# A change to a kernel

A Trainium2 kernel in raw Bass. Each change is traced through the code before it is run; then its result is given, and at the end why.

## The inputs

From the reference program:

~~~python
kernel_name = 'mk_sandwich_d2_jaxref_r4_47f5c3'
~~~

The reference program's inputs, by name, type and shape:

~~~text
L0_attn_x: float32 [8, 1024, 256]
L0_attn_W_qkv: float32 [256, 768]
L0_attn_b_qkv: float32 [768]
L0_attn_W_proj: float32 [256, 256]
L0_attn_b_proj: float32 [256]
L0_ffn_weight: float32 [256, 256]
L0_ffn_disha: float32 [64, 256]
L1_attn_ln1_g: float32 [256]
L1_attn_ln1_b: float32 [256]
L1_attn_Wq: float32 [256, 1024]
L1_attn_Wk: float32 [256, 1024]
L1_attn_Wv: float32 [256, 1024]
L1_attn_Wo: float32 [1024, 256]
L1_attn_ln2_g: float32 [256]
L1_attn_ln2_b: float32 [256]
L1_attn_Wf1: float32 [256, 1024]
L1_attn_Wf2: float32 [1024, 256]
L1_ffn_Wg: float32 [256, 8]
L1_ffn_W1: float32 [8, 256, 1024]
L1_ffn_b1: float32 [8, 1024]
L1_ffn_W2: float32 [8, 1024, 256]
L1_ffn_b2: float32 [8, 256]
~~~

## The kernel

This version passes the check below. Parts that the changes do not touch are left out, as marked.

~~~python
from contextlib import ExitStack
import concourse.bass as bass
from concourse import mybir
F32 = mybir.dt.float32
BF16 = mybir.dt.bfloat16
F32R = mybir.dt.float32r
I32 = mybir.dt.int32
U32 = mybir.dt.uint32
ALU = mybir.AluOpType
ACT = mybir.ActivationFunctionType
AX = mybir.AxisListType
P = 128
B, T, D = 8, 1024, 256
N = B * T
# ... lines 15 to 17 left out
HALF = 512
EPS = 1e-5
EPS_DEN = 1e-6
NEG = -1e30
# ... lines 22 to 28 left out
H1, DH1 = 16, 64
# ... lines 30 to 32 left out
G4 = 4
SUP = T // (G4 * P)
DV = DH1 + 1
E, HE = 8, 1024
CAP = -(-N * 2 * 105 // (E * 100))
CT = -(-CAP // P)
SLOTS = E * CT * P
# ... lines 40 to 45 left out
        self.evacuated = [sem(f"{name}_evacuated{s}") for s in range(slots)]
    def slot(self, u):
        return u % self.slots
# ... lines 49 to 52 left out
    def wait_evacuated(self, eng, b, u):
        eng.wait_ge(self.evacuated[u % self.slots], b * self.per + self.start + u // self.slots + 1)
# ... lines 55 to 59 left out
class Chain:
    def __init__(self, sem, name, per):
        self.sem, self.per, self.at = sem(name), per, 0
    def link(self, eng, b, ins):
        self.at += 1
        ins.then_inc(self.sem, 1)
        eng.wait_ge(self.sem, b * self.per + self.at)
    def mark(self, ins):
        self.at += 1
        ins.then_inc(self.sem, 1)
    def wait(self, eng, b):
        eng.wait_ge(self.sem, b * self.per + self.at)
    def done(self):
        assert self.at == self.per, (self.sem.name, self.at)
# ... lines 74 to 77 left out
def build(nc, x, W_qkv, b_qkv, W_proj, b_proj, weight, disha, g1, be1, Wq, Wk, Wv, Wo, g2, be2,
          Wf1, Wf2, Wg, W1, b1, W2, b2, out):
    x_rows = x.rearrange("b t d -> (b t) d")
# ... lines 81 to 94 stand in the diff
            constants(nc, ident, ident_bf, minus_half)
# ... lines 96 to 110 stand in the diff
        with nc.Block() as block:
            @block.gpsimd
            def _(pool):
                nc.gpsimd.memset(ident[:, :], 0.0).then_inc(made, 1)
                nc.gpsimd.memset(ident_bf[:, :], 0.0).then_inc(made, 1)
                nc.gpsimd.memset(minus_half[:, :], -0.5).then_inc(made, 1)
                pool.wait_ge(made, 3)
                for m in (ident, ident_bf):
                    nc.gpsimd.affine_select(out=m[:, :], in_=m[:, :], compare_op=ALU.not_equal,
                                            fill=1.0, base=0, pattern=[[-1, P]],
                                            channel_multiplier=1).then_inc(made, 1)
                pool.wait_ge(made, 5)
class LayerNorm:
    def __init__(self, nc, ctx, sem, name, n, calls, minus_half, on_act=False):
        self.nc, self.n, self.calls, self.minus_half = nc, n, calls, minus_half
# ... lines 126 to 186 left out
def softmax_layer(nc, ident, minus_half, x_rows, W_qkv, b_qkv, W_proj, b_proj, weight,
# ... lines 188 to 203 left out
    with ExitStack() as ctx:
        def sb(name, shape, dt=F32):
            return ctx.enter_context(nc.sbuf_tensor(name, shape, dt))
        def sem(name):
            return ctx.enter_context(nc.semaphore(name))
        psum_r = ctx.enter_context(nc.psum_tensor("a_scores", [P, 3, 2, HALF], F32))
        psum_o = ctx.enter_context(nc.psum_tensor("a_out", [P, HALF], F32))
        psum_g = ctx.enter_context(nc.psum_tensor("a_general", [P, HALF], F32))
# ... lines 212 to 225 left out
        one = sb("one", [P, 1])
# ... lines 227 to 240 left out
        made = sem("a_masks_made")
# ... lines 242 to 295 left out
            def _(pool):
                nc.gpsimd.memset(mask[:, :], 0.0).then_inc(made, 1)
                pool.wait_ge(made, 1)
                nc.gpsimd.affine_select(out=mask[:, HALF - P:HALF], in_=mask[:, HALF - P:HALF],
                                        compare_op=ALU.is_ge, fill=NEG, base=0, pattern=[[-1, P]],
                                        channel_multiplier=1).then_inc(made, 1)
                pool.wait_ge(made, 2)
                for h2 in range(2):
                    rows = slice(64 * h2 + 32, 64 * h2 + 64)
                    nc.gpsimd.memset(k_st[rows, :, :].bitcast(F32), 1.0).then_inc(made, 1)
                    pool.wait_ge(made, 3 + h2)
            @block.tensor
            def _(pe):
                pe.wait_ge(load, 16 * (8 + 8 * HB))
                for c in range(CD):
                    for o in range(CD):
                        last = nc.tensor.transpose(psum_r[:, 0, c, o * P:(o + 1) * P],
                                                   weight_sb[:, o, c * P:(c + 1) * P], ident[:, :])
                last.then_inc(turned, 1)
# ... lines 315 to 362 left out
        G = Ring(sem, "a_general", 1, PER_G)
        R = Ring(sem, "a_scores", 3, PER_R)
# ... lines 365 to 397 left out
        with nc.Block() as block:
# ... lines 399 to 767 left out
            def _(dve):
# ... lines 769 to 839 left out
                        G.wait_evacuated(dve, r, U["P", tiles[-1] // 2])
# ... lines 841 to 910 left out
                def after(b):
# ... lines 912 to 917 left out
                    for call in range(3):
                        for i in range(4):
                            tail_statistics(b, b, GU_AFTER, call, (2 * i, 2 * i + 1))
# ... lines 921 to 927 stand in the diff
    assert SUP == 2
    NGR = B * SUP
    NCH = G4 * NG
    NQK = 2 * NP
# ... lines 932 to 951 left out
    with ExitStack() as ctx:
        def sb(name, shape, dt=F32):
            return ctx.enter_context(nc.sbuf_tensor(name, shape, dt))
        def sem(name):
            return ctx.enter_context(nc.semaphore(name))
        R = 3
        psum_g = ctx.enter_context(nc.psum_tensor("l_general", [P, R, HALF], F32))
        psum_a = ctx.enter_context(nc.psum_tensor("l_scores", [P, 2, HALF], F32))
        psum_n = ctx.enter_context(nc.psum_tensor("l_num", [P, 2, HALF], F32))
        psum_u = ctx.enter_context(nc.psum_tensor("l_update", [P, HALF], F32))
# ... lines 962 to 965 left out
        wg = sb("l_wg", [P, CD, E])
        affine = sb("l_affine", [P, CD, 4])
        keep = sb("l_keep", [P, P], BF16)
# ... lines 969 to 974 stand in the diff
        kT = sb("l_kT", [P, NP, HALF])
        kt = sb("l_k", [P, G4, E1])
        v_aug = sb("l_v", [P, G4, H1, DV])
        state = sb("l_state", [P, NP, 2 * DV])
        scores = sb("l_scores_kept", [P, 2, 2, 4, P])
        den = sb("l_den", [P, 2, 4])
# ... lines 981 to 983 left out
# ... lines 984 to 989 stand in the diff
# ... lines 990 to 996 left out
        with nc.Block() as block:
            @block.gpsimd
            def _(pool):
                nc.gpsimd.memset(keep[:, :], 1.0).then_inc(made, 1)
                pool.wait_ge(made, 1)
                nc.gpsimd.affine_select(out=keep[:, :], in_=keep[:, :], compare_op=ALU.is_ge,
# ... lines 1003 to 1009 stand in the diff
                dve.wait_ge(filled, 1)
        G = Ring(sem, "l_general", R, N_ALL)
        A = Ring(sem, "l_scores", 2, NCH)
        NUM = Ring(sem, "l_num", 2, NCH)
        UP = Ring(sem, "l_update", 1, NCH)
# ... lines 1015 to 1022 stand in the diff
# ... lines 1023 to 1029 left out
        den_chain = Chain(sem, "l_den_chain", 2 * NCH)
# ... lines 1031 to 1036 left out
        def group_view(dram):
            return dram.rearrange("(g j p) d -> g p j d", p=P, j=G4)
        def of_group(view, g):
            return view[bass.ds(g, 1), :, :, :].rearrange("a p j d -> p (a j) d")
# ... lines 1041 to 1046 left out
        with nc.Block() as block:
            @block.sync
            def _(sp):
# ... lines 1050 to 1056 stand in the diff
                                 w.rearrange("(c p) n -> p c n", p=P)).then_inc(raw_loaded[n], 16)
                    if n == 0:
                        for k, vec in enumerate((g1, be1, g2, be2)):
                            sp.dma_start(affine[:, :, k], vec.rearrange("(c p) -> p c", p=P),
                                         allow_slow_non_contiguous=True).then_inc(raw_loaded[0], 16)
                for dst, w in ((wo, Wo), (wf1, Wf1), (wf2, Wf2), (wg, Wg)):
                    sp.dma_start(dst[:, :, :], w.rearrange("(c p) n -> p c n", p=P)).then_inc(load, 16)
# ... lines 1064 to 1083 stand in the diff
                    for c in range(CD):
# ... lines 1085 to 1128 left out
                def split_product(out, lhs, rhs):
                    terms = [(c, a, b) for c in range(CD)
                             for a, b in (("hi", "hi"), ("hi", "lo"), ("lo", "hi"))]
                    for k, (c, a, b) in enumerate(terms):
# ... lines 1133 to 1138 stand in the diff
                def next_v(r, g, U):
                    pe.wait_ge(lo_ready, CD * g + CD)
                    for j in range(G4):
# ... lines 1142 to 1162 left out
                def group(g, b, s, U, first, last_group):
# ... lines 1164 to 1189 left out
                    for n in range(NCH):
# ... lines 1191 to 1197 left out
                        for p2 in range(2):
# ... lines 1199 to 1202 left out
                            for h2 in range(2):
                                h4 = 2 * p2 + h2
                                last = nc.tensor.matmul(
                                    psum_n[:, NUM.slot(n), h4 * DV:(h4 + 1) * DV],
                                    scores[:, d % 2, h2, p % 4, :], v_aug[:, j, 4 * g4 + h4, :],
# ... lines 1208 to 1213 stand in the diff
                                                    kt[:, j, p * P:(p + 1) * P],
                                                    v_aug[:, j, 2 * p:2 * p + 2, :],
                                                    start=True, stop=True)
                        last.then_inc(UP.full[0], 1)
# ... lines 1218 to 1244 left out
                turn_last(NGR - 1, NGR - 1, units_after)
# ... lines 1246 to 1251 stand in the diff
                    for c in range(CD):
# ... lines 1253 to 1260 left out
                        ins.then_inc(G.evacuated[G.slot(u)], 1)
                def first_norms(g, s, call, stored=None):
                    src, dst, ready = ((x2[:, s, :, :], a3[:, s, :, :], a3_ready),
# ... lines 1264 to 1270 stand in the diff
                def next_v(r, U):
# ... lines 1272 to 1278 left out
                def group(g, b, s, U, first, last_group):
# ... lines 1280 to 1289 left out
                    for i in range(8):
# ... lines 1291 to 1293 left out
                        nc.scalar.copy(kt[:, j, half * HALF:(half + 1) * HALF],
                                       psum_g[:, G.slot(u), :]).then_inc(G.evacuated[G.slot(u)], 1)
                    for i in range(8):
# ... lines 1297 to 1303 stand in the diff
                                       ).then_inc(G.evacuated[G.slot(u)], 1)
                    if not last_group:
# ... lines 1306 to 1321 left out
            def _(pool):
# ... lines 1323 to 1328 left out
                def last_norms(g, s):
                    ln3.power(pool, g, 0)
                    pool.wait_ge(a3_normed, g + 1)
# ... lines 1332 to 1343 stand in the diff
                        nc.gpsimd.memset(state[:, :, :], 0.0).then_inc(cleared, 1)
# ... lines 1345 to 1352 left out
                low_weights(1)
# ... lines 1354 to 1359 stand in the diff
                    if k < 2:
# ... lines 1361 to 1363 left out
                def first_norms(g, b, s, part):
                    call, k = part // 3, part % 3
                    if part == 0:
                        dve.wait_ge(x2_loaded[s], b * 16 + 16)
                        chain1.at = 0
                    elif part == 3:
                        dve.wait_ge(a3_ready, g + 1)
                    src = a3 if call else x2
                    piece(ln1, dve, g, call, chain1, lambda j: src[:, s, j, :], k)
# ... lines 1373 to 1386 left out
                def high(r, g, U):
# ... lines 1388 to 1392 left out
                    for c in range(CD):
                        dve.wait_ge(diff_ready, CD * g + c + 1)
                        nc.vector.scalar_tensor_tensor(out=nT1["hi"][:, c, :], in0=whole[:, c, :],
                                                       scalar=SPLIT, in1=diff[:, c, :], op0=ALU.mult,
                                                       op1=ALU.subtract).then_inc(hi_ready, 1)
                def keep_logits(r, g, U):
# ... lines 1399 to 1407 stand in the diff
# ... lines 1408 to 1412 left out
                def add_a3(g, s, u0):
                    for i in range(2):
                        G.wait_full(dve, g, u0 + i)
                        nc.vector.tensor_tensor(a3[:, s, 2 * i:2 * i + 2, :],
# ... lines 1417 to 1419 left out
# ... lines 1420 to 1425 stand in the diff
                            last_norms(g - 1, 1 - s, LAST_NORMS.index(i))
                        u = U["QK"] + i
# ... lines 1428 to 1436 left out
                    for n in range(NCH):
# ... lines 1438 to 1440 left out
                        if n % 2 == 0 and n // 2 + 1 < NCH // 2:
                            mask_scores(g, n // 2 + 1)
# ... lines 1443 to 1450 stand in the diff
                                "p (h d) -> p h d", d=DH1),
# ... lines 1452 to 1459 stand in the diff
                            st = state[rows, 2 * g4:2 * g4 + 2, cols]
# ... lines 1461 to 1473 stand in the diff
# ... lines 1474 to 1490 left out
# ... lines 1491 to 1632 stand in the diff
    sizes = [CT // 5 + (i < CT % 5) for i in range(5)]
    GROUPS = [(sum(sizes[:i]), n) for i, n in enumerate(sizes)]
    NGR = len(GROUPS)
    NQ = 2 * NGR
    NW = 2 * CD * HE // HALF
# ... lines 1638 to 1655 left out
    with ExitStack() as ctx:
        def sb(name, shape, dt=F32):
            return ctx.enter_context(nc.sbuf_tensor(name, shape, dt))
        def sem(name):
            return ctx.enter_context(nc.semaphore(name))
# ... lines 1661 to 1667 left out
        rows = sb("e_rows", [P, 4, D])
# ... lines 1669 to 1672 left out
        w1 = {part: w[part][:, :, 0:NW // 2, :].rearrange("p s (c a) n -> p s c (a n)", c=CD)
              for part in w}
        w2 = {part: w[part][:, :, NW // 2:NW, :].rearrange("p s k (a n) -> p s (k a) n", n=D)
              for part in w}
# ... lines 1677 to 1705 left out
        with nc.Block() as block:
# ... lines 1707 to 1842 left out
            def _(dve):
# ... lines 1844 to 1903 left out
# ... lines 1904 to 1910 stand in the diff
    with ExitStack() as ctx:
        def sb(name, shape, dt=F32):
# ... lines 1913 to 1918 stand in the diff
        gathered = [sem(f"f_gathered{i}") for i in range(R)]
        x3_loaded = [sem(f"f_x3_loaded{i}") for i in range(R)]
        stored = [sem(f"f_stored{i}") for i in range(R)]
# ... lines 1922 to 1924 left out
        xv = x3_dram.rearrange("(g j p) d -> g p j d", p=P, j=XG)
        ov = out_rows.rearrange("(g j p) d -> g p j d", p=P, j=XG)
        with nc.Block() as block:
            @block.gpsimd
            def _(pool):
                def gather(g):
                    if g >= R:
# ... lines 1932 to 1941 stand in the diff
                for g in range(NG):
                    if g + 2 < NG:
                        gather(g + 2)
                    ln.power(pool, 0, g)
            @block.sync
            def _(sp):
                for g in range(NG):
                    if g >= R:
                        sp.wait_ge(stored[g % R], 16 * (g // R))
# ... lines 1951 to 1956 stand in the diff
                for s in stored:
# ... lines 1958 to 1975 stand in the diff
                    ln.wait_power(dve, 0, g)
                    for j in range(XG):
                        last = ln.apply(j, y1[:, r, j, :], y1[:, r, j, :])
                    chain.link(dve, 0, last)
                    dve.wait_ge(x3_loaded[r], 16 * (g // R + 1))
                    nc.vector.tensor_tensor(x3[:, r, :, :], x3[:, r, :, :], y1[:, r, :, :],
                                            ALU.add).then_inc(out_ready, 1)
                chain.done()
# ... lines 1984 to 2002 left out
~~~

## The check

Each version is built for the chip and then run in the instruction-level simulator with its race detector on. The run must end, and the outputs must be finite and agree with the reference within bounds. A version can fail by a data race, a semaphore race, a deadlock, NaN or inf, wrong values, a read of memory that it has not written, or a refusal by the build. The simulator fills memory that was never written with NaN and refuses most reads of bytes that still belong to an earlier tile.

## Change 1, to the kernel above

~~~diff
--- before.py
+++ after.py
@@ -81,14 +81,15 @@
     out_rows = out.rearrange("b t d -> (b t) d")
     x2_dram = nc.dram_tensor("x2_scratch", (N, D), F32).ap()
     x3_dram = nc.dram_tensor("x3_scratch", (N, D), F32).ap()
-    xf_dram = nc.dram_tensor("xf_scratch", (N, D), F32).ap()
     rows_dram = nc.dram_tensor("expert_rows_scratch", (SLOTS, D), F32).ap()
     y_dram = nc.dram_tensor("expert_out_scratch", (SLOTS + P, D), F32).ap()
     with ExitStack() as whole:
         def sb(name, shape, dt=F32):
             return whole.enter_context(nc.sbuf_tensor(name, shape, dt))
         ident = sb("ident", [P, P])
-        logits = sb("logits", [P, N // P, E])
+        gap = sb("gap", [P, N // P])
+        kept = sb("kept", [P, 2, N // P], BF16)
+        place = sb("row_of", [P, 2, N // P], I32)
         minus_half = sb("minus_half", [P, TT])
         with ExitStack() as ctx:
             ident_bf = ctx.enter_context(nc.sbuf_tensor("ident_bf", [P, P], BF16))
@@ -96,15 +97,9 @@
             softmax_layer(nc, ident, minus_half, x_rows, W_qkv, b_qkv, W_proj, b_proj,
                           weight, disha, x2_dram, rows_dram, y_dram)
         linear_layer(nc, ident, minus_half, x2_dram, g1, be1, Wq, Wk, Wv, Wo, g2, be2, Wf1, Wf2, Wg,
-                     x3_dram, xf_dram, logits)
-        with ExitStack() as ctx:
-            w1 = ctx.enter_context(nc.sbuf_tensor("w_first", [P, N // P], F32))
-            w2 = ctx.enter_context(nc.sbuf_tensor("w_second", [P, N // P], F32))
-            from1 = ctx.enter_context(nc.sbuf_tensor("from_first", [P, N // P], I32))
-            from2 = ctx.enter_context(nc.sbuf_tensor("from_second", [P, N // P], I32))
-            routing(nc, logits, xf_dram, rows_dram, w1, w2, from1, from2)
-            experts(nc, ident, rows_dram, W1, b1, W2, b2, y_dram)
-            combine(nc, minus_half, y_dram, x3_dram, w1, w2, from1, from2, out_rows)
+                     x3_dram, rows_dram, gap, kept, place)
+        experts(nc, ident, rows_dram, W1, b1, W2, b2, y_dram)
+        combine(nc, minus_half, y_dram, x3_dram, gap, kept, place, out_rows)
 def constants(nc, ident, ident_bf, minus_half):
     with ExitStack() as ctx:
         made = ctx.enter_context(nc.semaphore("c_made"))
@@ -921,7 +916,7 @@
                         summed(ln_t, b, chain_t)
                 turns(dve, turn, before, after)
 def linear_layer(nc, ident, minus_half, x2_dram, g1, be1, Wq, Wk, Wv, Wo, g2, be2, Wf1, Wf2, Wg,
-                 x3_dram, xf_dram, logits):
+                 x3_dram, rows_dram, gap, kept, place):
     NP = H1 // 2
     NG = H1 // 4
     ME = E1 // P
@@ -969,6 +964,8 @@
         x2 = sb("l_x2", [P, 2, G4, D])
         a3 = sb("l_a3", [P, 2, G4, D])
         norm = sb("l_norm", [P, G4, D])
+        with nc.sbuf_tensor("l_rows", [P, G4, D], F32) as rows:
+            pass
         nT1 = {part: sb(f"l_nT1_{part}", [P, CD, HALF], F32R) for part in ("hi", "lo")}
         nT2 = sb("l_nT2", [P, CD, HALF])
         qT = sb("l_qT", [P, NP, HALF])
@@ -984,6 +981,21 @@
         ex = o[:, :, :].rearrange("p s (a n) -> p (s a) n", n=HALF)
         whole = ex[:, 0:CD, :]
         diff = scores[:, 0, :, :, :].rearrange("p c h q -> p c (h q)")
+        ones = sb("l_ones", [P, P], BF16)
+        index = sb("l_index", [P, E])
+        lg = sb("l_logits", [P, G4, E])
+        t0 = sb("l_route", [P, 2, G4, E])
+        left = t0[:, 1, :, :]
+        best = sb("l_best", [P, 2, G4])
+        which = sb("l_which", [P, 2, G4])
+        picked = sb("l_picked", [P, 2, G4, E], BF16)
+        both = sb("l_both", [P, G4, E], BF16)
+        base = sb("l_base", [P, E])
+        one = sb("l_one", [P, 1])
+        count = lg
+        row = sb("l_row", [P, 2, G4])
+        to = sb("l_to", [P, 2, G4], I32)
+        COUNTS = 320
         load = sem("l_weights_loaded")
         raw_loaded = [sem(f"l_raw_weights_loaded{n}") for n in range(3)]
         made = sem("l_mask_made")
@@ -1003,7 +1015,12 @@
                                         fill=0.0, base=0, pattern=[[1, P]],
                                         channel_multiplier=-1).then_inc(made, 1)
                 nc.gpsimd.memset(state[:, :, :], 0.0).then_inc(made, 1)
-                pool.wait_ge(made, 3)
+                nc.gpsimd.memset(ones[:, :], 1.0).then_inc(made, 1)
+                nc.gpsimd.memset(one[:, :], 1.0).then_inc(made, 1)
+                nc.gpsimd.memset(base[:, :], -1.0).then_inc(made, 1)
+                for e in range(E):
+                    nc.gpsimd.memset(index[:, e:e + 1], float(e - E)).then_inc(made, 1)
+                pool.wait_ge(made, 6 + E)
             @block.vector
             def _(dve):
                 nc.vector.memset(v_aug[:, :, :, DH1:DV], 1.0).then_inc(filled, 1)
@@ -1015,8 +1032,17 @@
         x2_loaded = [sem(f"l_x2_loaded{i}") for i in range(2)]
         x3_ready = sem("l_x3_ready")
         xf_ready = sem("l_xf_ready")
+        rows_ready = sem("l_rows_ready")
+        picked_ready = sem("l_picked_ready")
+        counted = sem("l_counted")
+        to_ready = sem("l_to_ready")
+        scatter_begun = sem("l_scatter_begun")
+        rows_gone = sem("l_rows_gone")
+        x2_read = sem("l_x2_read")
+        scattered = [sem(f"l_scattered{k}") for k in range(2)]
+        route_chain = Chain(sem, "l_route_chain", 18)
+        COUNT_AT = 8
         x3_stored = sem("l_x3_stored")
-        xf_stored = sem("l_xf_stored")
         a3_ready = sem("l_a3_ready")
         a3_normed = sem("l_a3_normed")
         norm1_ready = sem("l_norm1_ready")
@@ -1050,7 +1076,7 @@
                 for ring in (G, A, NUM, UP):
                     ring.begin(sp)
                 sp.sem_inc(cleared, 1)
-                x2v, x3v, xfv = group_view(x2_dram), group_view(x3_dram), group_view(xf_dram)
+                x2v, x3v = group_view(x2_dram), group_view(x3_dram)
                 sp.dma_start(x2[:, 0, :, :], of_group(x2v, 0)).then_inc(x2_loaded[0], 16)
                 for n, w in enumerate((Wv, Wq, Wk)):
                     sp.dma_start(raw[n].rearrange("p (c a) n -> p c (a n)", c=CD),
@@ -1064,20 +1090,19 @@
                 def store(g, s):
                     sp.wait_ge(x3_ready, g + 1)
                     sp.dma_start(of_group(x3v, g), x2[:, s, :, :]).then_inc(x3_stored, 16)
-                    sp.wait_ge(xf_ready, g + 1)
-                    sp.dma_start(of_group(xfv, g), norm[:, :, :]).then_inc(xf_stored, 16)
                 def group(g, b, s, U, first, last):
                     if first:
                         sp.dma_start(x2[:, 1, :, :], of_group(x2v, 1)).then_inc(x2_loaded[1], 16)
                         return
                     store(g - 1, 1 - s)
                     if not last:
+                        sp.wait_ge(xf_ready, g)
+                        sp.sem_inc(x2_read, 1)
                         sp.wait_ge(x3_stored, g * 16)
                         sp.dma_start(x2[:, 1 - s, :, :], of_group(x2v, g + 1)).then_inc(x2_loaded[1 - s], 16)
                 groups(sp, group)
                 store(NGR - 1, 1)
                 sp.wait_ge(x3_stored, NGR * 16)
-                sp.wait_ge(xf_stored, NGR * 16)
             @block.tensor
             def _(pe):
                 def turn(g, u0, norm):
@@ -1133,6 +1158,18 @@
                         last = nc.tensor.matmul(out, lhs(a, c), rhs(b, c), start=(k == 0),
                                                 stop=(k == len(terms) - 1))
                     return last
+                def counts(g):
+                    pe.wait_ge(picked_ready, g + 1)
+                    flat = both[:, :, :].rearrange("p t e -> p (t e)")
+                    at = lambda t: psum_u[:, COUNTS + t * E:COUNTS + (G4 + 1) * E]
+                    nc.tensor.matmul(psum_u[:, COUNTS:COUNTS + E], keep[:, :], flat[:, 0:E],
+                                     start=True, stop=True, skip_group_check=True)
+                    for d in range(1, G4 + 1):
+                        last = nc.tensor.matmul(at(d), ones[:, :], flat[:, 0:(G4 + 1 - d) * E],
+                                                start=(d == 1), stop=True, skip_group_check=True)
+                    return nc.tensor.matmul(psum_u[:, COUNTS + E:COUNTS + G4 * E], keep[:, :],
+                                            flat[:, E:G4 * E], start=False, stop=True,
+                                            skip_group_check=True)
                 def turn_next(r, g, U):
                     pe.wait_ge(norm1_ready, g + 1)
                     turn(r, U["T1"], norm)
@@ -1208,6 +1245,8 @@
                                     start=False, stop=True, skip_group_check=True)
                         last.then_inc(NUM.full[NUM.slot(n)], 1)
                         UP.wait_free(pe, g, n)
+                        if n == COUNT_AT and not first:
+                            counts(g - 1)
                         for p2 in range(2):
                             p = 2 * g4 + p2
                             last = nc.tensor.matmul(psum_u[:, p2 * 2 * DV:(p2 + 1) * 2 * DV],
@@ -1246,6 +1285,8 @@
                 for c in range(CD):
                     G.wait_evacuated(pe, NGR - 1, units_after["T3"] + c)
                 last_logits(NGR - 1, units_after)
+                UP.wait_evacuated(pe, NGR - 1, NCH - 1)
+                counts(NGR - 1).then_inc(counted, 1)
             @block.scalar
             def _(act):
                 def turned(r, u0, nT, n):
@@ -1264,7 +1305,7 @@
                                        (a3[:, s, :, :], norm, norm1_ready))[call]
                     ln1.wait_power(act, g, call)
                     if call == 1 and stored is not None:
-                        act.wait_ge(xf_stored, stored)
+                        act.wait_ge(rows_ready, stored)
                     for j in range(G4):
                         last = ln1.apply(j, dst[:, j, :], src[:, j, :])
                     last.then_inc(ready, 1)
@@ -1297,7 +1338,7 @@
                         u = U["O"] + i
                         j, half = i // 2, i % 2
                         if not last_group and i in (0, 4):
-                            first_norms(g + 1, 1 - s, i // 4, None if first else g * 16)
+                            first_norms(g + 1, 1 - s, i // 4, None if first else g)
                         G.wait_full(act, g, u)
                         nc.scalar.copy(oT[:, 4 * half:4 * half + 4, j * P:(j + 1) * P],
                                        psum_g[:, G.slot(u), :].rearrange("p (m q) -> p m q", m=4)
@@ -1332,12 +1373,34 @@
                     nc.gpsimd.tensor_tensor(x2[:, s, :, :], x2[:, s, :, :], a3[:, s, :, :],
                                             ALU.add).then_inc(x3_ready, 1)
                     ln3.power(pool, g, 1)
+                def keep_rows(g, r, U):
+                    for u in range(U["QK"] + NQK - R, U["QK"] + NQK):
+                        G.wait_evacuated(pool, r, u)
+                    pool.wait_ge(xf_ready, g + 1)
+                    nc.gpsimd.tensor_tensor(
+                        rows[:, :, :], norm[:, :, :], one[:, :].rearrange(
+                            "p (j d) -> p j d", j=1).broadcast_to([P, G4, D]), ALU.mult
+                        ).then_inc(rows_ready, 1)
+                def scatter(g, src):
+                    pool.wait_ge(to_ready, g + 1)
+                    pool.sem_inc(scatter_begun, 1)
+                    for j in range(G4):
+                        for k in range(2):
+                            nc.gpsimd.indirect_dma_start(
+                                out=rows_dram,
+                                out_offset=bass.IndirectOffsetOnAxis(ap=to[:, k, j:j + 1], axis=0),
+                                in_=src[:, j, :], in_offset=None,
+                                bounds_check=SLOTS - 1, oob_is_err=False).then_inc(scattered[k], 16)
                 def group(g, b, s, U, first, last_group):
                     if not first:
                         last_norms(g - 1, 1 - s)
+                        keep_rows(g - 1, g, U)
                     if not last_group:
                         for call in range(2):
                             ln1.power(pool, g + 1, call)
+                    if not first:
+                        scatter(g - 1, rows)
+                    if not last_group:
                         low(g + 1)
                     ln2.power(pool, g, 0)
                     if s == 1 and not last_group:
@@ -1354,6 +1417,9 @@
                 low_weights(2)
                 groups(pool, group)
                 last_norms(NGR - 1, 1)
+                scatter(NGR - 1, norm)
+                for k in range(2):
+                    pool.wait_ge(scattered[k], NGR * G4 * 16)
             @block.vector
             def _(dve):
                 def piece(ln, dve, g, call, chain, tile, k):
@@ -1399,9 +1465,77 @@
                     for i in range(2):
                         u = U["L"] + i
                         G.wait_full(dve, r, u)
-                        dst = logits[:, bass.ds(g * G4 + 2 * i, 2), :]
-                        nc.vector.tensor_copy(dst, psum_g[:, G.slot(u), 0:2 * E].rearrange(
-                            "p (j e) -> p j e", j=2)).then_inc(G.evacuated[G.slot(u)], 1)
+                        nc.vector.tensor_copy(lg[:, 2 * i:2 * i + 2, :],
+                                              psum_g[:, G.slot(u), 0:2 * E].rearrange(
+                                                  "p (j e) -> p j e", j=2)).then_inc(G.evacuated[G.slot(u)], 1)
+                    G.wait_evacuated(dve, r, U["L"] + 1)
+                def over(t):
+                    return t.rearrange("p (t a) -> p t a", a=1).broadcast_to([P, G4, E])
+                ids = index[:, :].rearrange("p (a e) -> p a e", a=1).broadcast_to([P, G4, E])
+                def choose(g, step):
+                    k, t = step // 6, t0[:, 0, :, :]
+                    src = left if k else lg
+                    if step == 0:
+                        route_chain.at = 0
+                    else:
+                        route_chain.wait(dve, g)
+                    if step % 6 == 0:
+                        ins = nc.vector.tensor_reduce(best[:, k, :], src[:, :, :], AX.X, ALU.max)
+                    elif step % 6 == 1:
+                        ins = nc.vector.tensor_tensor(t, src[:, :, :], over(best[:, k, :]), ALU.is_equal)
+                    elif step % 6 == 2:
+                        ins = nc.vector.tensor_tensor(t, t, ids, ALU.mult)
+                    elif step % 6 == 3:
+                        ins = nc.vector.tensor_reduce(which[:, k, :], t, AX.X, ALU.min)
+                    elif step % 6 == 4:
+                        ins = nc.vector.tensor_tensor(picked[:, k, :, :], ids, over(which[:, k, :]),
+                                                      ALU.is_equal)
+                    elif step == 5:
+                        ins = nc.vector.scalar_tensor_tensor(out=left[:, :, :], in0=picked[:, 0, :, :],
+                                                             scalar=NEG, in1=lg[:, :, :],
+                                                             op0=ALU.mult, op1=ALU.add)
+                    else:
+                        nc.vector.tensor_tensor(gap[:, bass.ds(g * G4, G4)], best[:, 1, :],
+                                                best[:, 0, :], ALU.subtract)
+                        nc.vector.tensor_tensor(both[:, :, :], picked[:, 0, :, :], picked[:, 1, :, :],
+                                                ALU.add).then_inc(picked_ready, 1)
+                        return
+                    route_chain.mark(ins)
+                def take_counts(g):
+                    seen = psum_u[:, COUNTS:COUNTS + (G4 + 1) * E].rearrange("p (t e) -> p t e", e=E)
+                    route_chain.at = 11
+                    route_chain.mark(nc.vector.tensor_tensor(
+                        count[:, :, :], seen[:, 0:G4, :],
+                        base[:, :].rearrange("p (a e) -> p a e", a=1).broadcast_to([P, G4, E]), ALU.add))
+                    route_chain.wait(dve, g)
+                    route_chain.mark(nc.vector.tensor_tensor(base[:, :], base[:, :], seen[:, G4, :], ALU.add))
+                def locate(g, step):
+                    route_chain.wait(dve, g)
+                    tiles = bass.ds(g * G4, G4)
+                    if step == 0:
+                        ins = nc.vector.tensor_tensor(
+                            t0[:, :, :, :], picked[:, :, :, :],
+                            count[:, :, :].rearrange("p (a t) e -> p a t e", a=1).broadcast_to(
+                                [P, 2, G4, E]), ALU.mult)
+                    elif step == 1:
+                        ins = nc.vector.tensor_reduce(row[:, :, :], t0[:, :, :, :], AX.X, ALU.add)
+                    elif step == 2:
+                        ins = nc.vector.tensor_scalar(kept[:, :, tiles], row[:, :, :], float(CAP), None,
+                                                      ALU.is_lt)
+                    elif step == 3:
+                        ins = nc.vector.scalar_tensor_tensor(out=row[:, :, :], in0=which[:, :, :],
+                                                             scalar=float(CT * P), in1=row[:, :, :],
+                                                             op0=ALU.mult, op1=ALU.add)
+                    elif step == 4:
+                        ins = nc.vector.tensor_tensor(row[:, :, :], row[:, :, :], kept[:, :, tiles],
+                                                      ALU.mult)
+                    else:
+                        nc.vector.tensor_scalar(place[:, :, tiles], row[:, :, :], float(SLOTS), None,
+                                                ALU.add)
+                        nc.vector.tensor_scalar(to[:, :, :], row[:, :, :], float(SLOTS), None,
+                                                ALU.add).then_inc(to_ready, 1)
+                        return
+                    route_chain.mark(ins)
                 def mask_scores(g, d):
                     for h2 in range(2):
                         A.wait_full(dve, g, 2 * d + h2)
@@ -1420,6 +1554,8 @@
                                                 ALU.add).then_inc(G.evacuated[G.slot(u0 + i)], 1)
                     for i in range(2):
                         G.wait_evacuated(dve, g, u0 + i)
+                CHOOSE = {n: (2 * n, 2 * n + 1) for n in range(6)}
+                LOCATE = {COUNT_AT + 1 + n: (2 * n, 2 * n + 1) for n in range(3)}
                 def group(g, b, s, U, first, last_group):
                     for i in range(NQK):
                         if not first and i in LAST_NORMS:
@@ -1443,8 +1579,13 @@
                         NUM.wait_full(dve, g, n)
                         num = psum_n[:, NUM.slot(n), 0:4 * DV].rearrange("p (h d) -> p h d", d=DV)
                         den_chain.at = 2 * n
-                        den_chain.link(dve, g, nc.vector.tensor_scalar(den[:, 0, :], num[:, :, DH1],
-                                                                       EPS_DEN, None, ALU.max))
+                        den_chain.mark(nc.vector.tensor_scalar(den[:, 0, :], num[:, :, DH1],
+                                                               EPS_DEN, None, ALU.max))
+                        if not first and n in LOCATE:
+                            locate(g - 1, LOCATE[n][0])
+                        den_chain.wait(dve, g)
+                        if not first and n in CHOOSE:
+                            choose(g - 1, CHOOSE[n][0])
                         den_chain.link(dve, g, nc.vector.reciprocal(den[:, 1, :], den[:, 0, :]))
                         nc.vector.tensor_tensor(
                             o[:, j % 2, g4 * 4 * DH1:(g4 + 1) * 4 * DH1].rearrange(
@@ -1452,8 +1593,14 @@
                             num[:, :, 0:DH1],
                             den[:, 1, :].rearrange("p (h a) -> p h a", a=1).broadcast_to([P, 4, DH1]),
                             ALU.mult).then_inc(NUM.evacuated[NUM.slot(n)], 1)
+                        if not first and n in CHOOSE:
+                            choose(g - 1, CHOOSE[n][1])
+                        if not first and n in LOCATE:
+                            locate(g - 1, LOCATE[n][1])
                         NUM.wait_evacuated(dve, g, n)
                         UP.wait_full(dve, g, n)
+                        if n == COUNT_AT and not first:
+                            take_counts(g - 1)
                         up = psum_u[:, 0:4 * DV].rearrange("p (a d) -> p a d", a=2)
                         for h2 in range(2):
                             rows, cols = slice(64 * h2, 64 * h2 + 64), slice(h2 * DV, h2 * DV + DV)
@@ -1461,13 +1608,17 @@
                             last = nc.vector.tensor_tensor(st, st, up[rows, :, cols], ALU.add)
                         last.then_inc(UP.evacuated[0], 1)
                     if not last_group:
+                        if not first:
+                            for k in range(2):
+                                dve.wait_ge(scattered[k], g * G4 * 16)
+                            dve.sem_inc(rows_gone, 1)
                         high(g, g + 1, U)
                     add_a3(g, s, U["W"])
                     chain2.at = 0
                     ln2.variance(dve, g, 0, chain2, lambda j: a3[:, s, j, :])
                     ln2.wait_power(dve, g, 0)
                     if not first:
-                        dve.wait_ge(xf_stored, g * 16)
+                        dve.wait_ge(rows_ready, g)
                     for j in range(G4):
                         last = ln2.apply(j, norm[:, j, :], a3[:, s, j, :])
                     last.then_inc(norm2_ready, 1)
@@ -1491,142 +1642,12 @@
                 for part in range(8):
                     last_norms(NGR - 1, 1, part)
                 keep_logits(NGR - 1, NGR - 1, units_after)
-def routing(nc, logits, xf_dram, rows_dram, w1, w2, from1, from2):
-    NT = N // P
-    with ExitStack() as ctx:
-        def sb(name, shape, dt=F32):
-            return ctx.enter_context(nc.sbuf_tensor(name, shape, dt))
-        def sem(name):
-            return ctx.enter_context(nc.semaphore(name))
-        psum = ctx.enter_context(nc.psum_tensor("r_psum", [P, 2, HALF], F32))
-        before = sb("r_before", [P, P])
-        ones = sb("r_ones", [P, P])
-        index = sb("r_index", [P, E])
-        best = [sb("r_best", [P, NT]), sb("r_second", [P, NT])]
-        place = [sb("r_place_first", [P, NT]), sb("r_place_second", [P, NT])]
-        picked = [sb("r_picked_first", [P, NT, E]), sb("r_picked_second", [P, NT, E])]
-        left = sb("r_left", [P, NT, E])
-        t0 = sb("r_t0", [P, NT, E])
-        both = sb("r_both", [P, NT, E])
-        count = [sb("r_count0", [P, NT, E]), sb("r_count1", [P, NT, E])]
-        kept = sb("r_kept", [P, NT])
-        row = sb("r_row", [P, NT])
-        gap = sb("r_gap", [P, NT])
-        gate = [sb("r_gate_first", [P, NT]), sb("r_gate_second", [P, NT])]
-        to = [sb("r_to_first", [P, NT], I32), sb("r_to_second", [P, NT], I32)]
-        XG = 4
-        xf = sb("r_xf", [P, 4, XG, D])
-        made = sem("r_made")
-        step = sem("r_step")
-        gap_ready = sem("r_gap_ready")
-        exp_ready = sem("r_exp_ready")
-        picked_ready = sem("r_picked_ready")
-        counted = sem("r_counted")
-        to_ready = sem("r_to_ready")
-        xf_loaded = [sem(f"r_xf_loaded{i}") for i in range(4)]
-        scattered = [sem(f"r_scattered{i}") for i in range(4)]
-        def spread(t):
-            return t[:, :].rearrange("p (t a) -> p t a", a=1).broadcast_to([P, NT, E])
-        with nc.Block() as block:
-            @block.gpsimd
-            def _(pool):
-                for e in range(E):
-                    nc.gpsimd.memset(index[:, e:e + 1], float(e - E)).then_inc(made, 1)
-                nc.gpsimd.memset(ones[:, :], 1.0).then_inc(made, 1)
-                nc.gpsimd.memset(before[:, :], 1.0).then_inc(made, 1)
-                pool.wait_ge(made, E + 2)
-                nc.gpsimd.affine_select(out=before[:, :], in_=before[:, :], compare_op=ALU.is_ge,
-                                        fill=0.0, base=-1, pattern=[[1, P]],
-                                        channel_multiplier=-1).then_inc(made, 1)
-                pool.wait_ge(made, E + 3)
-                pool.wait_ge(to_ready, 1)
-                for g in range(NT // XG):
-                    pool.wait_ge(xf_loaded[g % 4], 16 * (g // 4 + 1))
-                    for j in range(XG):
-                        for k in range(2):
-                            nc.gpsimd.indirect_dma_start(
-                                out=rows_dram,
-                                out_offset=bass.IndirectOffsetOnAxis(
-                                    ap=to[k][:, g * XG + j:g * XG + j + 1], axis=0),
-                                in_=xf[:, g % 4, j, :], in_offset=None,
-                                bounds_check=SLOTS - 1, oob_is_err=False
-                            ).then_inc(scattered[g % 4], 16)
-                for i in range(4):
-                    pool.wait_ge(scattered[i], 16 * 2 * XG * (NT // XG // 4))
-            @block.sync
-            def _(sp):
-                xv = xf_dram.rearrange("(g j p) d -> g p j d", p=P, j=XG)
-                for g in range(NT // XG):
-                    if g >= 4:
-                        sp.wait_ge(scattered[g % 4], 16 * 2 * XG * (g // 4))
-                    sp.dma_start(xf[:, g % 4, :, :], xv[g]).then_inc(xf_loaded[g % 4], 16)
-            @block.tensor
-            def _(pe):
-                pe.wait_ge(made, E + 3)
-                pe.wait_ge(picked_ready, 1)
-                sel = both[:, :, :].rearrange("p t e -> p (t e)")
-                nc.tensor.matmul(psum[:, 0, 0:NT * E], before[:, :], sel, start=True, stop=True)
-                nc.tensor.matmul(psum[:, 1, 0:NT * E], ones[:, :], sel, start=True,
-                                 stop=True).then_inc(counted, 1)
-            @block.scalar
-            def _(act):
-                act.wait_ge(gap_ready, 1)
-                nc.scalar.activation(gap[:, :], gap[:, :], ACT.Exp).then_inc(exp_ready, 1)
-            @block.vector
-            def _(dve):
-                at = [0]
-                def link(ins):
-                    at[0] += 1
-                    ins.then_inc(step, 1)
-                    dve.wait_ge(step, at[0])
-                idx = index[:, :].rearrange("p (a e) -> p a e", a=1).broadcast_to([P, NT, E])
-                dve.wait_ge(made, E)
-                src = logits
-                for k in range(2):
-                    link(nc.vector.tensor_reduce(best[k][:, :], src[:, :, :], AX.X, ALU.max))
-                    link(nc.vector.tensor_tensor(t0[:, :, :], src[:, :, :], spread(best[k]), ALU.is_equal))
-                    link(nc.vector.tensor_tensor(t0[:, :, :], t0[:, :, :], idx, ALU.mult))
-                    link(nc.vector.tensor_reduce(place[k][:, :], t0[:, :, :], AX.X, ALU.min))
-                    link(nc.vector.tensor_tensor(picked[k][:, :, :], idx, spread(place[k]), ALU.is_equal))
-                    if k == 0:
-                        link(nc.vector.scalar_tensor_tensor(out=left[:, :, :], in0=picked[0][:, :, :],
-                                                            scalar=NEG, in1=logits[:, :, :],
-                                                            op0=ALU.mult, op1=ALU.add))
-                        src = left
-                nc.vector.tensor_tensor(gap[:, :], best[1][:, :], best[0][:, :],
-                                        ALU.subtract).then_inc(gap_ready, 1)
-                nc.vector.tensor_tensor(both[:, :, :], picked[0][:, :, :], picked[1][:, :, :],
-                                        ALU.add).then_inc(picked_ready, 1)
+                for step in range(12):
+                    choose(NGR - 1, step)
                 dve.wait_ge(counted, 1)
-                total = psum[:, 1, 0:NT * E].rearrange("p (t e) -> p t e", e=E)
-                within = psum[:, 0, 0:NT * E].rearrange("p (t e) -> p t e", e=E)
-                nc.vector.memset(count[0][:, 0:1, :], 0.0)
-                link(nc.vector.tensor_copy(count[0][:, 1:NT, :], total[:, 0:NT - 1, :]))
-                a, d = 0, 1
-                while d < NT:
-                    nc.vector.tensor_copy(count[1 - a][:, 0:d, :], count[a][:, 0:d, :])
-                    link(nc.vector.tensor_tensor(count[1 - a][:, d:NT, :], count[a][:, d:NT, :],
-                                                 count[a][:, 0:NT - d, :], ALU.add))
-                    a, d = 1 - a, 2 * d
-                link(nc.vector.tensor_tensor(count[a][:, :, :], count[a][:, :, :], within, ALU.add))
-                dve.wait_ge(exp_ready, 1)
-                link(nc.vector.tensor_scalar(gate[1][:, :], gap[:, :], 1.0, None, ALU.add))
-                link(nc.vector.reciprocal(gate[0][:, :], gate[1][:, :]))
-                link(nc.vector.tensor_tensor(gate[1][:, :], gate[0][:, :], gap[:, :], ALU.mult))
-                for k, (w, source) in enumerate(((w1, from1), (w2, from2))):
-                    link(nc.vector.tensor_tensor(t0[:, :, :], picked[k][:, :, :], count[a][:, :, :],
-                                                 ALU.mult))
-                    link(nc.vector.tensor_reduce(row[:, :], t0[:, :, :], AX.X, ALU.add))
-                    link(nc.vector.tensor_scalar(kept[:, :], row[:, :], float(CAP), None, ALU.is_lt))
-                    link(nc.vector.scalar_tensor_tensor(out=row[:, :], in0=place[k][:, :],
-                                                        scalar=float(CT * P), in1=row[:, :],
-                                                        op0=ALU.mult, op1=ALU.add))
-                    link(nc.vector.tensor_tensor(row[:, :], row[:, :], kept[:, :], ALU.mult))
-                    nc.vector.tensor_scalar(source[:, :], row[:, :], float(SLOTS), None, ALU.add)
-                    ins = nc.vector.tensor_scalar(to[k][:, :], row[:, :], float(SLOTS), None, ALU.add)
-                    link(ins)
-                    link(nc.vector.tensor_tensor(w[:, :], gate[k][:, :], kept[:, :], ALU.mult))
-                dve.sem_inc(to_ready, 1)
+                take_counts(NGR - 1)
+                for step in range(6):
+                    locate(NGR - 1, step)
 def experts(nc, ident, rows_dram, W1, b1, W2, b2, y_dram):
     MH = HE // P
     TURN = E // 2
@@ -1904,7 +1925,7 @@
                 for k in range(NW):
                     low(0, None, k - NW, ("W", 0, k))
                 turns(dve, turn)
-def combine(nc, minus_half, y_dram, x3_dram, w1, w2, from1, from2, out_rows):
+def combine(nc, minus_half, y_dram, x3_dram, gap, kept, place, out_rows):
     XG = 4
     NG = N // P // XG
     R = 4
@@ -1913,6 +1934,10 @@
             return ctx.enter_context(nc.sbuf_tensor(name, shape, dt))
         def sem(name):
             return ctx.enter_context(nc.semaphore(name))
+        gate = sb("f_gate", [P, 2, N // P])
+        w = sb("f_weight", [P, 2, N // P])
+        exp_ready = sem("f_exp_ready")
+        step = sem("f_gate_step")
         y1 = sb("f_y_first", [P, R, XG, D])
         y2 = sb("f_y_second", [P, R, XG, D])
         x3 = sb("f_x3", [P, R, XG, D])
@@ -1932,10 +1957,10 @@
                         pool.wait_ge(out_ready, g - R + 1)
                     for j in range(XG):
                         t = g * XG + j
-                        for dst, idx in ((y1, from1), (y2, from2)):
+                        for k, dst in enumerate((y1, y2)):
                             nc.gpsimd.indirect_dma_start(
                                 out=dst[:, g % R, j, :], out_offset=None, in_=y_dram,
-                                in_offset=bass.IndirectOffsetOnAxis(ap=idx[:, t:t + 1], axis=0)
+                                in_offset=bass.IndirectOffsetOnAxis(ap=place[:, k, t:t + 1], axis=0)
                             ).then_inc(gathered[g % R], 16)
                 gather(0)
                 gather(1)
@@ -1951,6 +1976,7 @@
                     sp.dma_start(x3[:, g % R, :, :], xv[g]).then_inc(x3_loaded[g % R], 16)
             @block.scalar
             def _(act):
+                nc.scalar.activation(gap[:, :], gap[:, :], ACT.Exp).then_inc(exp_ready, 1)
                 for g in range(NG):
                     act.wait_ge(out_ready, g + 1)
                     act.dma_start(ov[g], x3[:, g % R, :, :]).then_inc(stored[g % R], 16)
@@ -1958,18 +1984,27 @@
                     act.wait_ge(s, 16 * (NG // R))
             @block.vector
             def _(dve):
+                dve.wait_ge(exp_ready, 1)
+                nc.vector.tensor_scalar(gate[:, 1, :], gap[:, :], 1.0, None, ALU.add).then_inc(step, 1)
+                dve.wait_ge(step, 1)
+                nc.vector.reciprocal(gate[:, 0, :], gate[:, 1, :]).then_inc(step, 1)
+                dve.wait_ge(step, 2)
+                nc.vector.tensor_tensor(gate[:, 1, :], gate[:, 0, :], gap[:, :], ALU.mult).then_inc(step, 1)
+                dve.wait_ge(step, 3)
+                nc.vector.tensor_tensor(w[:, :, :], gate[:, :, :], kept[:, :, :], ALU.mult).then_inc(step, 1)
+                dve.wait_ge(step, 4)
                 for g in range(NG):
                     r = g % R
                     dve.wait_ge(gathered[r], 32 * XG * (g // R + 1))
                     for j in range(XG):
                         t = g * XG + j
-                        last = nc.vector.tensor_scalar(y1[:, r, j, :], y1[:, r, j, :], w1[:, t:t + 1],
+                        last = nc.vector.tensor_scalar(y1[:, r, j, :], y1[:, r, j, :], w[:, 0, t:t + 1],
                                                        None, ALU.mult)
                     chain.link(dve, 0, last)
                     for j in range(XG):
                         t = g * XG + j
                         last = nc.vector.scalar_tensor_tensor(
-                            out=y1[:, r, j, :], in0=y2[:, r, j, :], scalar=w2[:, t:t + 1],
+                            out=y1[:, r, j, :], in0=y2[:, r, j, :], scalar=w[:, 1, t:t + 1],
                             in1=y1[:, r, j, :], op0=ALU.mult, op1=ALU.add)
                     chain.link(dve, 0, last)
                     ln.variance(dve, 0, g, chain, lambda j: y1[:, r, j, :])
~~~

### Trace

1. Hunks in order.
- Top level: drops `xf_dram`, `logits`, `routing`; adds `gap`, `kept`, `place`.
- `linear_layer`: `l_rows` is opened and closed at once, then small routing tiles, `COUNTS = 320`.
- Setup block: new memsets, `made` to `6 + E`.
- Semaphores: `rows_ready`, `picked_ready`, `counted`, `to_ready`, `scattered[2]`, `route_chain` (18).
- Sync: no xf store; waits `xf_ready` before reloading x2.
- Tensor: `counts` in `psum_u` columns 320 to 359, at n = 8 and in the tail.
- Scalar: waits `rows_ready` in place of `xf_stored`.
- Pool: `keep_rows`, `scatter`.
- Vector: `choose`, `take_counts`, `locate`, scatter waits.
- `combine`: gates computed there.

2. Space. Outer tiles: minus 64·8·4 = 2048, plus 256 + 256 + 512 = 1024. The linear layer adds 256+32+128+256+32+32+128+64+32+4+32+32 = 1028 bytes. The net there is about 4 bytes before padding. In `combine`, 1024 for gates replaces the four removed 256-byte tiles. The full total is not printed, and growth is negligible.

3. `l_rows` shares bytes. It takes 4·256·4 = 4096 bytes and is released before `nT1["hi"]`, 2·512·4 = 4096, so the two evidently coincide. Can the Pool write overtake TensorE reads? `keep_rows` waits for units `NQK - R` to `NQK` of group g, one per slot. Matmuls complete in program order, so all Q and K products are done. V for g was made by `next_v` earlier. The `kt` units use plain copies of eight 512-column banks, which fits transposes of `kT`, but their matmul lines are left out.

4. The next write of those bytes is `high(g, g + 1, U)`. Before it come `dve.wait_ge(scattered[k], g * G4 * 16)`. For g = 1: one scatter, four DMAs per k, 64. For g = 14: 14 scatters, 896. Each value is a full total, and the next scatter cannot start before a later `to_ready`, so partial DMA counts cannot satisfy it. Closed.

5. `norm`. `keep_rows(g - 1, ...)` waits `xf_ready >= g`, copies, and increments `rows_ready` to g. ScalarE call 1 waits `stored = g`; VectorE before `ln2.apply` waits `rows_ready, g`. The last scatter reads `norm` itself and waits only `to_ready`. Is `norm` complete? `to_ready` follows `choose`, which follows the logits, made from the normalised rows through PSUM; nothing after the tail's `last_norms` rewrites it.

6. x2 reload. `store(g - 1)` waits `x3_ready`; then `xf_ready >= g` and `x3_stored >= 16g` precede the load. The removed xf store carried no other reader's wait. The `sem_inc` lines on `x2_read`, `rows_gone` and `scatter_begun` have no printed waiter, so they cannot race with one.

7. `route_chain`. Steps 0 to 10 mark 11; step 11 waits at 11 and marks none. `take_counts` sets `at = 11` and marks 12 and 13. `locate` steps 0 to 4 mark 14 to 18; step 5 waits 18. The period is 18. `base` is read, waited on, then updated; the update is waited on at 13.

8. Timing on VectorE. Choose occupies n = 0 to 5, so `picked_ready` comes at n = 5. TensorE needs it at n = 8; `take_counts` runs at n = 8 after `UP.wait_full`; locate uses n = 9, 10, 11 of 16. Pool's `scatter` waits for n = 11, after the two `ln1.power` calls VectorE may need earlier; `low(g + 1)` is fed by `high`, after the loop. No cycle in printed lines. The call of `keep_logits` inside a group is left out, so its place before the n loop is not visible.

9. Count arithmetic. `keep[k, q]` is 1 for q >= k, an inclusive prefix; `base` starts at -1, so ranks start at 0. The first matmul writes 320:328. d = 1 writes 328:360 with start; d = 2, 3, 4 add 24, 16 and 8 columns; the last adds prefixes to 328:352. Tile t receives all earlier tiles, and column block 4 the group total.

10. Does a clear spoil this? The d = 1 start clears the bank's bits, including 320:328, but that block is never accumulated again. The update matmuls at columns 0:260 also start with clears. The Trainium skill's PSUM page says only bits are cleared and unwritten bytes stay readable, so `take_counts` reads sound sums. Both engines' turns on the bank are fenced by `UP.full` and `UP.evacuated`; VectorE's queue is strict FIFO, so the later update's increment follows the count reads.

11. Values. A kept row becomes (e - 8)·CT·P + rank + SLOTS = e·CT·P + rank. A dropped one becomes SLOTS: beyond `SLOTS - 1` for the scatter, and the spare row of `y_dram` for the gather. bf16 holds 0 and 1 exactly. `left` is half 1 of `t0` while `t` is half 0. `count = lg` is overwritten only after step 5 has read the logits.

12. Operands. Matmul operands are bf16 from SBUF into fp32 PSUM. Pool's copy in `keep_rows` touches SBUF only: `rows`, `norm`, `one`. The [P, 2, G4, E] operands merge, since the broadcast count has contiguous t and e.

13. `to`. In group g `locate` rewrites it after group g - 1 waited for all earlier scatters. In the last group that wait is skipped by `if not last_group`. The tail `locate(15)` rewrites `to` with no completion wait on scatter(14). Can its indices still be unread? The DMA page says a gpsimd DMA's descriptors are computed by Q7 cores, so indices are consumed in generating them; Pool's later `ln2.power(pool, 15, 0)` is waited on by VectorE before the tail. That orders the issue side. It does not order DMA completion, and whether the detector books the index read to completion is not shown. This stays the weakest place.

14. `combine`. `exp_ready` precedes the first gate operation; `step` 1 to 4 link sum, reciprocal, product and weight. `w` is read as a scalar only after step 4. `kept` and `place` were finished in an earlier block.

15. Weighing. The riskiest new access is the shared `l_rows` memory, closed by the QK evacuation waits and the `scattered` wait before `high`. The tail rewrite of `to` is the one remaining doubt, as a possible race. No certain fault appears on the printed lines, so the forecast is a pass.

Verdict before the run: it passes the check (chance of passing: 68 in 100).

### Result

The version failed with a data race.

~~~text
RaceCondition: Single-core race (core 0)
READ(l_rows) without proper synchronization with prior op WRITE(l_rows) which is Pool instruction #866, but this READ is only synchronized with Pool instructions through #865. The current op is SDMA packets on SWDGE queue 0 (qPoolDynamic) engines 0,1,2,3,4,5,6,7,8,9,10,11,12,13,14,15 (#112 on engine 0).
Prior Instruction I-12106 :  PL TensorTensor wait:S[l_xf_ready]>=15 out=[dt.float32@l_rows_set:[[1024, 128], [1, 1024]]] in=[dt.float32@l_norm_set:[[1024, 128], [1, 1024]], dt.float32@l_one_set:[[1, 128], [0, 4], [0, 256]]] op=AluOpType.mult  update:S[l_rows_ready]++1
Current Instruction I-12111 :  PL DMACopy out=[dt.float32@expert_rows_scratch_set:[[256, 17408], [1, 256]]] in=[dt.float32@l_rows_set:[[1024, 128], [1, 256]], dt.int32@l_to_set:[[8, 128], [1, 1]], R[Pool_val_17407_12109]] queue=qPoolDynamic mode=Copy oob_is_err=False cce_op=AluOpType.bypass single_packet=False ant_dge_precooked=False  update:S[l_scattered0]+=16
~~~

## Trying a fix

The message orders the DMA's read of `l_rows` only behind Pool instructions through #865, while the `keep_rows` multiply is #866. Its wait `l_xf_ready>=15` means g = 14, so this is the last group's `scatter(g - 1, rows)`. `scatter` waits `to_ready` only, which says that VectorE wrote the indices; issue order on Pool does not make the DMA wait for the multiply's completion. Earlier groups put two `ln1.power` calls between, likely ordering it through VectorE; `if not last_group` drops them here. The new `scatter` lacks a wait on its source. Each scatter must wait for what it reads: `rows_ready` for `rows`, and plainly `xf_ready` for `norm`. The tail `locate` likewise rewrites `to` without waiting for scatter 14; 15·64 = 960 per `scattered` semaphore closes that.

~~~diff
--- before.py
+++ after.py
@@ -1382,5 +1382,6 @@
                             "p (j d) -> p j d", j=1).broadcast_to([P, G4, D]), ALU.mult
                         ).then_inc(rows_ready, 1)
-                def scatter(g, src):
+                def scatter(g, src, ready):
+                    pool.wait_ge(ready, g + 1)
                     pool.wait_ge(to_ready, g + 1)
                     pool.sem_inc(scatter_begun, 1)
@@ -1400,5 +1401,5 @@
                             ln1.power(pool, g + 1, call)
                     if not first:
-                        scatter(g - 1, rows)
+                        scatter(g - 1, rows, rows_ready)
                     if not last_group:
                         low(g + 1)
@@ -1418,5 +1419,5 @@
                 groups(pool, group)
                 last_norms(NGR - 1, 1)
-                scatter(NGR - 1, norm)
+                scatter(NGR - 1, norm, xf_ready)
                 for k in range(2):
                     pool.wait_ge(scattered[k], NGR * G4 * 16)
@@ -1647,4 +1648,6 @@
                 dve.wait_ge(counted, 1)
                 take_counts(NGR - 1)
+                for k in range(2):
+                    dve.wait_ge(scattered[k], (NGR - 1) * G4 * 16)
                 for step in range(6):
                     locate(NGR - 1, step)
~~~

The multiply's own increment brings `rows_ready` to g + 1, so the wait covers #866 before any descriptor reads `rows`. `xf_ready` reached every g + 1 for the removed store, so 16 is reachable. The wait for 960 cannot deadlock: scatter 14 needs only `to_ready` 15, given inside the last group. Scatter 15 follows `to_ready` 16, after that wait, so its increments are safe. No space is added. The remaining risk is a fault in the tail that this race hid. Chance of passing: 80 in 100.

The patched version passed the check.

The run confirms that the race on `l_rows` is gone; the patched version was not run on a chip. The patch cures it: `scatter` starts only after the copy. That the two `ln1.power` calls order the earlier groups is inferred, since the lines of `LayerNorm` are left out. No run tested the wait for 960 alone, so it is not proven necessary. That each scatter "must" wait on its own source semaphore is too strict for `norm`: by step 5, `to_ready` 16 already follows the logits, which are made from `norm`, though some lines of that chain are left out. "scatter 14 needs only `to_ready` 15" is false: as patched it also needs `rows_ready` 15, which `keep_rows` supplies.

## Why change 1 failed

A Pool instruction's completion gates what waits on its semaphore and does not hold back the next Pool instruction, by the Trainium skill's GPSIMD page, and here the check took Pool's order as no order for the DMA's read. Before the change `routing` waited `xf_loaded` for the scatter's source, besides `to_ready`.

On a chip it was not run whether stale bytes could be scattered. The choose, count and locate work in between probably gives the copy ample time.

The trace in hindsight. Step 5 stopped short. It followed `rows_ready` to ScalarE ("ScalarE call 1 waits `stored = g`") and VectorE, both of which wait before overwriting `norm`, and never asked what the scatter waits for before reading `rows`. Steps 3 and 4 checked the reads of those bytes before the copy and the write after the scatter, but not that the copy precedes its own reader. Step 8 looked at `scatter` for deadlock only. Setting the one semaphore that `scatter` waits on against the one that the copy increments, and then looking for a chain between them in the last group, would have shown it. Step 15 then called the shared `l_rows` memory closed and the rewrite of `to` the one remaining doubt, which was false for the same reason.

Step 13 raised the tail rewrite of `to` and left it open: by its argument the indices are consumed when descriptors are generated, which does not order the DMA's completion. The patched version waits for the earlier scatters there, so it no longer has that gap; whether it would have been reported alone is not run.

To carry over. When a compute instruction, here on Pool, fills a buffer that a DMA issued from the same engine then reads, look for a wait on that instruction's own semaphore or an explicit drain before the DMA, or for a chain of waits that starts from it or, as the check counts, from a later compute instruction of the same engine. Queue order alone does not supply it, nor does a wait on another operand's semaphore with no such chain behind it.
